# A change to a kernel

A Trainium2 kernel in raw Bass for eight cores. Each change is traced through the code before it is run; then its result is given, and at the end why.

## The inputs

From the reference program:

~~~python
kernel_name = 'mk_macaron_d1_jaxref_4096_70c49c'
~~~

The reference program's inputs, by name, type and shape, before any split over the cores:

~~~text
L0_attn_x: float32 [2, 4096, 4096]
L0_attn_Wq: float32 [4096, 4096]
L0_attn_Wk: float32 [128, 4096]
L0_attn_Wv: float32 [128, 4096]
L0_attn_Wo: float32 [4096, 4096]
L0_ffn_W_base: float32 [4096, 4096]
L0_ffn_b_base: float32 [4096]
L0_ffn_W_router: float32 [8, 4096]
L0_ffn_A: float32 [8, 16, 4096]
L0_ffn_B: float32 [8, 4096, 16]
~~~

## The kernel

This version passes the check below. Parts that the changes do not touch are left out, as marked.

~~~python
import numpy as np
import concourse.bass as bass
import concourse.mybir as mybir
from concourse.bass_utils import run_bass_kernel_spmd
from collections import deque
from contextlib import ExitStack
F32 = mybir.dt.float32
BF16 = mybir.dt.bfloat16
AX = mybir.AxisListType
ALU = mybir.AluOpType
ACT = mybir.ActivationFunctionType
D = 4096
NC = 32
H = 32
DH = 128
OWN = 1024
# ... lines 17 to 21 left out
PE, ACE, DVE, POOL, SP = "tensor", "scalar", "vector", "gpsimd", "sync"
ENGS = (SP, POOL, ACE, DVE, PE)
class Prog:
# ... lines 25 to 27 left out
    def emit(self, e, fn, waits=(), inc=True):
        self.ops[e].append((fn, tuple(t for t in waits if t is not None), e if inc else None, 1))
        if inc:
            self.cnt[e] += 1
        return (e, self.cnt[e])
    def dma(self, e, sem, out, in_, waits=()):
        self.cnt.setdefault(sem, 0)
        self.cnt[sem] += 16
        self.ops[e].append((lambda q, o=out, i=in_: q.dma_start(out=o, in_=i),
                            tuple(t for t in waits if t is not None), sem, 16))
        return (sem, self.cnt[sem])
    def drain(self, e=DVE):
        self.ops[e].append((lambda v: v.drain(), (), None, 0))
    def now(self, e):
        return (e, self.cnt[e]) if self.cnt[e] else None
def resh(ap, shape):
    names = [chr(97 + i) for i in range(len(shape))]
    return ap.rearrange("p (" + " ".join(names) + ") -> p " + " ".join(names),
                        **{n: s for n, s in zip(names, shape)})
class Region:
    def __init__(self, t, off, words):
        self.t, self.off, self.end = t, off, off + words
    def f32(self, words, shape=None):
        o = self.off
        self.off += words
        assert self.off <= self.end, (self.off, self.end)
        ap = self.t[:, o:o + words]
        return resh(ap, shape) if shape else ap
    def bf16(self, n, shape=None):
        ap = self.f32((n + 1) // 2).bitcast(BF16)
        return resh(ap, shape) if shape else ap
    def sub(self, words):
        o = self.off
        self.off += words
        assert self.off <= self.end, (self.off, self.end)
        return Region(self.t, o, words)
    def again(self):
        return Region(self.t, self.off, self.end - self.off)
def build():
    nc = bass.Bass("TRN2", target_bir_lowering=False, dynamic_dma_scratch_size=2048)
    dt = lambda n, s, d=F32, k="ExternalInput": nc.dram_tensor(n, s, d, kind=k).ap()
    xp_h = dt("xp", [12, 128, NC * 128])
    xr_h = dt("xr", [3, NC, 128, 512])
    wb_h = dt("wb", [NC, 128, D])
    wq_h = dt("wq", [NC, 128, D])
    wo_h = dt("wo", [NC, 128, D])
    wk_h = dt("wk", [128, D])
    wv_h = dt("wv", [128, D])
    wa_h = dt("wa", [128, D])
    wr_h = dt("wr", [128, NC * 8])
    bs_h = dt("bs", [128, D])
    bb_h = dt("bb", [128, NC])
# ... lines 80 to 84 left out
    out_h = dt("out", [2, NC, 128, 512], F32, "ExternalOutput")
    x1h = dt("x1h", [3, NC, 128, 512], F32, "Internal")
    x2h = dt("x2h", [2, NC, 128, 512], F32, "Internal")
    ctx = ExitStack()
    E = ctx.enter_context
    arena = E(nc.sbuf_tensor("arena", [128, AW], F32))
    PS = E(nc.psum_tensor("PS", [128, 4096], F32))
    bank = lambda b: PS[:, b * 512:(b + 1) * 512]
    bankh = lambda b: PS[:, b * 512:(b + 1) * 512].bitcast(BF16)
    pr = Prog()
    root = Region(arena, 0, AW)
    cst = root.sub(1488)
    XCR = [root.sub(8192) for _ in range(3)]
    OR = root.sub(16384)
    WR = [root.sub(2048) for _ in range(3)]
    SGR = root.sub(4096)
    KVR = root.sub(4096)
    xc = [r.again().bf16(NC * 512, (NC, 512)) for r in XCR]
    wring = [r.bf16(NC * 128, (NC, 128)) for r in WR]
    hslot = [w[:, hf * 16:hf * 16 + 16, :] for w in wring for hf in range(2)]
    stg_r = SGR.again()
    stg = [stg_r.f32(2048) for _ in range(2)]
# ... lines 107 to 117 left out
    rst = cst.f32(NC * 8)
# ... lines 119 to 122 left out
    m1 = cst.f32(4)
    m2 = cst.f32(4)
# ... lines 125 to 129 left out
    msb = [cst.f32(128) for _ in range(2)]
    o1 = OR.again()
    ring_r = o1.sub(4736)
    ring4 = [ring_r.again().f32(4096)[:, k * 1024:(k + 1) * 1024] for k in range(4)]
    ring4 += [KVR.again().f32(4096)[:, k * 1024:(k + 1) * 1024] for k in range(4)]
    ring4 += [None] * 4 + [XCR[2].again().f32(8192)[:, k * 1024:(k + 1) * 1024] for k in range(8)]
# ... lines 136 to 138 left out
    f1 = dict(ar=f_ar,
              acc1=o1.f32(1536), acc2=o1.f32(1536))
    bbr = o1.sub(2048)
    f1["bb"] = bbr.again().bf16(D)
    kt = [bbr.f32(512) for _ in range(2)]
    csb = [bbr.f32(512) for _ in range(2)]
    hwr = o1.sub(768)
    f1["hw"] = hwr.bf16(EXT)
    rhr = o1.sub(1536)
    f1["rh"] = rhr.again().f32(1536)
    tabh = [rhr.f32(512) for _ in range(2)]
    xsr = o1.sub(2048)
    f1["xs"] = [xsr.f32(512) for _ in range(4)]
    tmr = o1.sub(1024)
    csr = [tmr.f32(512) for _ in range(2)] + csb
    sqr = o1.sub(1024)
    f1["sqs"] = [sqr.again().f32(1024)[:, k * 512:(k + 1) * 512] for k in range(2)]
    vTb = [sqr.bf16(512) for _ in range(2)]
    OT = OR.again().bf16(2 * H * 512, (2, H, 512))
# ... lines 158 to 178 stand in the diff
    krb = kvr.bf16(EXT)
    vext = kvr.bf16(NKC * 130, (NKC, 130))
    tab = [[kvr.f32(512) for _ in range(2)] for _ in range(2)]
    att = XCR[2].again()
    sgb = [att.bf16(3072) for _ in range(2)]
    rt1 = [att.f32(512) for _ in range(2)]
    rt2 = [att.f32(512) for _ in range(2)]
    qrb = [att.bf16(512) for _ in range(2)]
    utm = [att.f32(128) for _ in range(8)]
    obf = [att.bf16(128) for _ in range(8)]
    usm = [att.f32(16) for _ in range(2)]
    x2v = XCR[2].again().f32(8192)
    xbuf = [KVR.again().f32(4096), x2v[:, 0:4096], x2v[:, 4096:8192], SGR.again().f32(4096)]
# ... lines 192 to 199 left out
    def load_half(src, dst, tile=None, hf=0):
        k = stg_n[0] % 2
        stg_n[0] += 1
        assert all(q[0] != k for q in stg_q)
        stg_q.append((k, pr.dma(SP, "stg%d" % k, stg[k], src, [stg_free[k]]), dst, tile, hf))
    hfree = deque()
    def cast_half(extra=None, parts=1):
        k, g, dst, tile, hf = stg_q.pop(0)
        ws = [g, extra]
        if dst is None:
            n, toks = hfree.popleft()
            dst = hslot[n]
            ws += toks
            if hf is None:
                tile["n"].append(n)
            else:
                wt_done[tile]["w"][hf] = dst
                wt_done[tile]["n"][hf] = n
        elif tile is not None and tile >= 3 and hf == 0:
            free = wt_done[tile - 3].get("end")
            assert free is not None, tile
            ws.append(free)
        s3 = resh(stg[k], (16, 128))
        n = 16 // parts
        c = None
        for j in range(parts):
            c = pr.emit(ACE, lambda a, d=dst[:, j * n:(j + 1) * n, :], s=s3[:, j * n:(j + 1) * n, :]:
                        a.activation(d, s, ACT.Copy), ws if j == 0 else [])
        stg_free[k] = c
        if hf is None:
            tile["tok"].append(c)
        elif tile is not None:
            wt_done[tile]["tok"][hf] = c
        return c
    def stage(src, dst, extra=None, parts=1):
        load_half(src, dst, None, 0)
        return cast_half(extra, parts)
    wt_n = [0]
    wt_done = {}
    def wload(src, half=None, k=None):
# ... lines 240 to 244 left out
        for hf in ((0, 1) if half is None else (half,)):
            load_half(src[:, hf * 2048:(hf + 1) * 2048], w[:, hf * 16:(hf + 1) * 16, :], k, hf)
        return k
    def hload(src):
        k = wt_n[0]
        wt_n[0] += 1
        wt_done[k] = {"tok": [None, None], "w": [None, None], "n": [None, None]}
        for hf in range(2):
            load_half(src[:, hf * 2048:(hf + 1) * 2048], None, k, hf)
        return k
    def hend(k, tok):
        d = wt_done[k]
        for n in d.get("n", (2 * (k % 3), 2 * (k % 3) + 1)):
            hfree.append((n, [tok]))
    def wcast():
        cast_half()
        cast_half()
    def wtile(src, parts=1, half=None, k=None):
        k = wload(src, half, k)
        for _ in ((0, 1) if half is None else (half,)):
            cast_half(None, parts)
        return k
    g_n = [0]
    bank_free = {}
    def kpart(wk, rhs_t, rdy=(), stop=False, chunks=range(NC), g=None, per=None):
        w = wt_done[wk]["w"]
        tk = wt_done[wk]["tok"]
        if g is None:
# ... lines 273 to 275 left out
        tok = None
        for n, c in enumerate(chunks):
            ws = []
            if n == 0:
                ws = [tk[0], bank_free.get(b)] + list(rdy)
# ... lines 281 to 285 left out
            if per is not None:
# ... lines 287 to 289 left out
    def aphase_piece(f, xct, p, rdy, lo=None):
        b = 4 + p // 2
        o = (p % 2) * 256
        tok = None
        for c in range(NC):
            ws = list(rdy) + [ar_free[p // 2]] if c == 0 else []
            tok = pr.emit(PE, lambda t, c=c, b=b, o=o, p=p: t.matmul(
                bank(b)[:, o:o + 136], xct[:, c, p * 128:(p + 1) * 128], f["ar"][:, c, :],
# ... lines 298 to 300 left out
    def rcolumn(f, t, r_tok, b6_free):
        rh = f["rh"][:, t * 512:(t + 1) * 512]
        tok = None
        for p in range(4):
            tok = pr.emit(PE, lambda q, p=p: q.matmul(
                bank(6)[:, p:p + 1], rh[0:1, p * 128:(p + 1) * 128], one1[0:1, 0:1],
                start=True, stop=True), [r_tok, b6_free, c_set] if p == 0 else [], p == 3)
        return pr.emit(ACE, lambda a: a.activation(rcol, bank(6)[:, 0:4], ACT.Copy), [tok, gt["d"]])
    def gating(f, t, a_tok, rc):
        arv = resh(PS[:, 4 * 512:6 * 512], (4, 256))
        pr.emit(DVE, lambda v: v.tensor_copy(ltm, arv[:, :, 128:136]), [a_tok])
        pr.drain()
        pr.emit(DVE, lambda v: v.reduce_max(m1, ltm, axis=AX.X))
        pr.drain()
        b8 = lambda x: x.unsqueeze(2).broadcast_to([128, 4, 8])
        pr.emit(DVE, lambda v: v.tensor_tensor(eq1, ltm, b8(m1), ALU.is_equal))
        pr.drain()
        pr.emit(DVE, lambda v: v.scalar_tensor_tensor(msk, eq1, -1e30, ltm, ALU.mult, ALU.add))
        pr.drain()
        pr.emit(DVE, lambda v: v.reduce_max(m2, msk, axis=AX.X))
        pr.drain()
        pr.emit(DVE, lambda v: v.tensor_tensor(eq2, msk, b8(m2), ALU.is_equal))
        pr.emit(DVE, lambda v: v.tensor_tensor(dm, m1, m2, ALU.subtract))
        pr.drain()
        d = pr.emit(DVE, lambda v: v.tensor_tensor(dm, dm, rcol, ALU.mult), [rc])
        pr.emit(ACE, lambda a: a.activation(p1, dm, ACT.Sigmoid, scale=2.0), [d])
        return pr.emit(ACE, lambda a: a.activation(p2, dm, ACT.Sigmoid, scale=-2.0))
    def gated(f, t, s):
        arv = resh(PS[:, 4 * 512:6 * 512], (4, 256))
# ... lines 330 to 332 left out
        pr.drain()
        pr.emit(DVE, lambda v: v.tensor_tensor(eq1, eq1, eq2, ALU.add))
        pr.drain()
        h4 = resh(hwt, (4, 8, 16))
        tok = None
        for p in range(4):
            tok = pr.emit(DVE, lambda v, p=p: v.tensor_tensor(
                h4[:, p], resh(arv[:, p, 0:128], (8, 16)),
# ... lines 341 to 343 left out
    def gtrans(f, t, tok):
# ... lines 345 to 350 left out
        hw = pr.emit(ACE, lambda a: a.activation(
            f["hw"][:, t * 512:(t + 1) * 512], bankh(4)[:, 0:512], ACT.Copy), [tp])
        ar_free[0], ar_free[1] = hw, tok
        return hw
    def bpart(f, of, t, g, hw_tok):
        return pr.emit(PE, lambda q, b=g % 4: q.matmul(
            bank(b), f["bb"][:, of * 128:(of + 1) * 128], f["hw"][:, t * 512:(t + 1) * 512],
            start=False, stop=True), [hw_tok])
    ev_n = [0]
    xs_ld = {}
    xs_free = [[] for _ in range(4)]
    st_tok = {}
    def load_xs(f, n, src, extra=()):
        k = n % 4
        xs_ld[n] = pr.dma(SP, "xs%d" % k, f["xs"][k], src, list(xs_free[k]) + list(extra))
# ... lines 366 to 372 stand in the diff
        j = n % 2
        xs = f["xs"][k]
# ... lines 375 to 381 stand in the diff
            pr.drain()
            ev = pr.emit(DVE, lambda v: v.scalar_tensor_tensor(
# ... lines 384 to 390 stand in the diff
        st = pr.dma(POOL, "st%d" % k, dst, xs, [ev])
        st_tok[(kind, of, t)] = st
        free = [st]
        s = f["sqs"][j]
        if stat == "late":
            sb = s.bitcast(BF16)
            pr.emit(ACE, lambda a: a.activation(sb[:, 0:512], xs, ACT.Copy), [ev, sqs_free[j]])
            sq = pr.emit(ACE, lambda a: a.activation(sb[:, 512:1024], xs, ACT.Square))
            late.setdefault((kind, t), []).append((sb, sq, j))
            free.append(sq)
        elif stat:
            a1 = f["acc1"][:, t * 512:(t + 1) * 512]
            a2 = f["acc2"][:, t * 512:(t + 1) * 512]
            sq = pr.emit(ACE, lambda a: a.activation(s, xs, ACT.Square), [ev, sqs_free[j]])
            p = pr.emit(POOL, lambda q: q.tensor_tensor(a1, a1, xs, ALU.add), [ev, acc_tok.get((kind, t))])
            q2 = pr.emit(POOL, lambda q: q.tensor_tensor(a2, a2, s, ALU.add), [sq])
            acc_tok[(kind, t)] = q2
            sqs_free[j] = q2
            free += [p, sq]
        xs_free[k] = free
        return ev
    late = {}
    def stat_mm(f, kind, t, n, bm_, bs_, ws=()):
        if n == 0:
            for src, b in ((f["acc1"], bm_), (f["acc2"], bs_)):
                pr.emit(PE, lambda q, b=b, s_=src[:, t * 512:(t + 1) * 512]: q.matmul(
                    bank(b), onesf, s_, start=True, stop=False), [acc_tok[(kind, t)]] + list(ws), False)
        sb, sq, j = late[(kind, t)][n]
        pr.emit(PE, lambda q: q.matmul(bank(bm_), onesb, sb[:, 0:512], start=False, stop=(n == 2)), [sq], False)
        tok = pr.emit(PE, lambda q: q.matmul(bank(bs_), onesb, sb[:, 512:1024], start=False, stop=(n == 2)))
        sqs_free[j] = tok
        return tok
    def stat_end(f, t, bm_, bs_, tok):
        a1 = f["acc1"][:, t * 512:(t + 1) * 512]
        a2 = f["acc2"][:, t * 512:(t + 1) * 512]
        pr.emit(ACE, lambda a: a.activation(a1, bank(bm_), ACT.Copy), [tok])
# ... lines 427 to 447 stand in the diff
            return hslot[self.d["n"][k]]
        def s1(self, ws=()):
            self.t1 = pr.emit(DVE, lambda v: v.tensor_tensor(self.sw[0], self.w(0), self.w(1), ALU.add),
                              self.d["tok"][0:2] + list(ws))
        def s23(self, ws=()):
            pr.drain()
            self.t2 = pr.emit(DVE, lambda v: v.tensor_tensor(self.sw[1], self.sw[0], self.w(2), ALU.subtract),
                              self.d["tok"][2:3] + list(ws))
            self.t3 = pr.emit(DVE, lambda v: v.tensor_tensor(self.w(0), self.w(2), self.w(0), ALU.subtract))
        def s4(self, ws=()):
            pr.drain()
            self.t4 = pr.emit(DVE, lambda v: v.tensor_tensor(self.sw[2], self.w(3), self.sw[1], ALU.subtract),
                              self.d["tok"][3:4] + list(ws))
    ps_n = [0]
    pt_free = [None]
    def product(w, r, ws, low=()):
        b = ps_n[0] % 6
        ps_n[0] += 1
        tok = None
        for c in range(16):
            last = c == 15 and not low
            tok = pr.emit(PE, lambda q, c=c, last=last: q.matmul(
                bank(b), w[:, c, :], r[:, c, :], start=(c == 0), stop=last),
                [bank_free.get(b)] + list(ws) if c == 0 else [], last)
# ... lines 472 to 478 stand in the diff
        lo, hi = slice(0, 16), slice(16, 32)
# ... lines 480 to 512 stand in the diff
    SLOT = (0, 1, 2, 0, 1, 2, 0, 1, 0, 3, 0, 3)
    def load_piece(i):
        k = SLOT[i]
        for hf in range(2):
            ex = [stg_free[hf]] if k == 3 else [xb_free[k]]
            xp_ld[(i, hf)] = pr.dma(SP, "xp%d%s" % (k, "ab"[hf]), xbuf[k][:, hf * 2048:(hf + 1) * 2048],
                                    xp_h[i][:, hf * 2048:(hf + 1) * 2048], ex)
    msb_free = [None, None]
# ... lines 521 to 526 left out
    def xsl(i, hf=None):
        t, p = i // 4, i % 4
        cs = slice(0, NC) if hf is None else slice(hf * 16, hf * 16 + 16)
        return xc[t][:, cs, p * 128:(p + 1) * 128]
    def piece_cast(i):
        k = SLOT[i]
        for hf in range(2):
            x = resh(xbuf[k], (NC, 128))[:, hf * 16:hf * 16 + 16, :]
            cast_tok[(i, hf)] = pr.emit(ACE, lambda a, x=x, hf=hf: a.activation(xsl(i, hf), x, ACT.Copy),
                                        [xp_ld[(i, hf)]] + ([xb_free[1], xb_free[2]] if i == 8 else []))
    def piece_mean(i):
        mm = None
# ... lines 539 to 546 left out
        pr.drain()
        k = SLOT[i]
        ctr_tok[i] = xb_free[k] = pr.emit(DVE, lambda v: v.tensor_tensor(
            xsl(i), resh(xbuf[k], (NC, 128)), msb[j].unsqueeze(1).broadcast_to([128, NC, 128]), ALU.subtract))
        if k == 3:
            stg_free[0] = stg_free[1] = ctr_tok[i]
    def piece_ag(i):
# ... lines 554 to 556 left out
        tok = None
        for c in range(NC):
            ws = [ctr_tok[i], ar_tok, ar_free[p // 2], b7_free[0]] if c == 0 else []
            pr.emit(PE, lambda q, c=c: q.matmul(
                bank(b)[:, o:o + 136], xsl(i)[:, c, :], f1["ar"][:, c, :],
# ... lines 562 to 566 left out
    def rchain(f, t, src, tok):
        rh = f["rh"][:, t * 512:(t + 1) * 512]
        ln = pr.emit(ACE, lambda a: a.activation(rh, src, ACT.Ln, bias=eps4, scale=4.0), [tok, c_set])
        return ln, pr.emit(ACE, lambda a: a.activation(rh, rh, ACT.Exp, scale=-0.5), [ln])
# ... lines 571 to 574 left out
    def gate_a(t):
        G = resh(bank(7), (4, 128))
        D4 = resh(f_dg, (4, 128))
# ... lines 578 to 580 left out
        pr.drain()
        vc = pr.emit(DVE, lambda v: v.reduce_sum(f_vc, D4, axis=AX.X))
        ln = pr.emit(ACE, lambda a: a.activation(rcol, f_vc, ACT.Ln, bias=eps4, scale=4.0 / D), [vc, gt["d"]])
        rc = pr.emit(ACE, lambda a: a.activation(rcol, rcol, ACT.Exp, scale=-0.5), [ln])
        gate["s"] = gating(f1, t, ap_tok[4 * t + 3], rc)
    def gate_b(t):
        mm = pr.emit(PE, lambda q: q.matmul(bank(6), onesf, f_dg, start=True, stop=True),
                     [gate["dg"], b6_free[0]])
        dg_free[0] = mm
        b6_free[0], rh_ok[t] = rchain(f1, t, bank(6), mm)
    def gate_c(t):
        gate["hw"] = gated(f1, t, gate["s"])
    def gate_d(t):
        hw = gtrans(f1, t, gate["hw"])
        hw_tok[t] = (ACE, max(hw[1], bb_tok[1], rh_ok[t][1]))
# ... lines 596 to 600 left out
    c_cst = pr.dma(SP, "cst", rst, wr_h)
# ... lines 602 to 607 left out
    pr.ops[POOL].append((lambda q: q.drain(), (memz,), None, 0))
    W = {}
    W[0] = wtile(wb_h[0])
# ... lines 611 to 620 left out
    pr.emit(ACE, lambda a: a.activation(f1["ar"][:, :, 128:136], resh(rst, (NC, 8)), ACT.Copy), [c_cst])
    stage(wa_h[:, 0:2048], f1["ar"][:, 0:16, 0:128])
    ar_tok = stage(wa_h[:, 2048:4096], f1["ar"][:, 16:32, 0:128])
    load_piece(4)
    piece_cast(4)
    W[1] = wtile(wb_h[1])
    load_piece(5)
    piece_cast(5)
    W[2] = wtile(wb_h[2])
# ... lines 630 to 638 left out
    def f1_k(of, t, rdy=(), per=None):
        g, tok = kpart(W[of], xc[t], rdy, per=per)
# ... lines 641 to 643 left out
        of, t, g = pend.pop(0)
        mm = bpart(f1, of, t, g, hw_tok[t] if of < 3 else None)
# ... lines 646 to 648 left out
    def first(of, t, per=None):
# ... lines 650 to 679 left out
    for _ in range(3):
# ... lines 681 to 697 left out
    for _ in range(3):
# ... lines 699 to 709 left out
    def pair_load(key, src, t, c, slot, slot_key, waits):
        rg_ld[key] = pr.dma(SP, "rg%s" % slot_key, slot, src[t, c:c + 2].rearrange("c p n -> p c n"),
                            [rg_free.get(slot_key)] + list(waits))
# ... lines 713 to 730 left out
        for _ in range(k):
# ... lines 732 to 747 left out
    def cs_load(t, j, waits=()):
        cs = csr[2 * j:2 * j + 2]
        pr.dma(SP, "cs%d" % j, cs[0], cos_h[t], [cs_free[j]] + list(waits))
        cs_ld[t] = pr.dma(SP, "cs%d" % j, cs[1], sin_h[t])
    def x1_center(k):
        for _ in range(k):
# ... lines 754 to 767 left out
    for _ in range(3):
        f1_b()
    for of in range(3, 29):
# ... lines 771 to 783 left out
    def f1_late(t, n, ws=()):
        return stat_mm(f1, "ffn", t, n, MB[t][0], MB[t][1], ws)
    def f1_last(of, t, per=None):
        g, tok = kpart(W[of], xc[t], (), per=per)
        mm = bpart(f1, of, t, g, None)
# ... lines 789 to 802 left out
    g, tok, mm = f1_last(29, 2)
    f1_lev(29, 2, g, mm)
    g, tok, mm = f1_last(30, 2, at(18, lambda: f1_late(2, 0, stat_ws)))
    f1_lev(30, 2, g, mm)
    g, tok, mm = f1_last(31, 2, at(18, lambda: f1_late(2, 1)))
    f1_lev(31, 2, g, mm)
    xdone[2] = tok
    g, tok, mm = f1_last(29, 0, at(18, lambda: f1_late(2, 2)))
# ... lines 811 to 813 left out
    g, tok, mm = f1_last(30, 0, at(18, lambda: f1_late(0, 0, stat_ws)))
    x1_center(4)
    f1_lev(30, 0, g, mm)
    g, tok, mm = f1_last(31, 0, at(18, lambda: f1_late(0, 1)))
# ... lines 818 to 820 left out
    g, tok, mm = f1_last(29, 1, at(18, lambda: f1_late(0, 2)))
# ... lines 822 to 827 left out
    g, tok, mm = f1_last(30, 1)
# ... lines 829 to 835 left out
    g, tok, mm = f1_last(31, 1, at(18, lambda: f1_late(1, 0, c2_end)))
# ... lines 837 to 847 left out
    def tables(t, j):
# ... lines 849 to 853 left out
        dst = tabh if t == 2 else tab[t]
        pr.emit(DVE, lambda v: v.tensor_tensor(dst[0], cs[0], a2, ALU.mult), [ld, evac_end, r2_tok[t]])
        cs_free[j] = tab_tok[t] = pr.emit(DVE, lambda v: v.tensor_tensor(dst[1], cs[1], a2, ALU.mult))
        pr.drain()
        return dst
    st_all = [st_tok[("ffn", 31, t)] for t in range(3)] + [st_tok[("ffn", 30, 1)], st_tok[("ffn", 29, 1)]]
    def rope(src, tb, dst, t1, t2, eng, ws, wadd=()):
# ... lines 861 to 863 left out
        if eng == DVE:
            pr.drain()
# ... lines 866 to 869 left out
    def kv_mm(t, which, per=None):
# ... lines 871 to 873 left out
        tok = None
# ... lines 875 to 930 left out
    bank_free[0] = kv_free[0]
    kv_mm(0, 0)
    v_evac(2)
    bank_free[1] = kv_free[1]
# ... lines 935 to 944 left out
    NU = 2 * H
    q_pe = {}
# ... lines 947 to 950 left out
    cmb = {}
    tp_pe = {}
    o_ev = {}
    sb_n = [0]
    sb_free = {}
# ... lines 956 to 958 left out
        h, hf = u // 2, u % 2
# ... lines 960 to 962 left out
        tok = None
# ... lines 964 to 973 left out
        q_pe[u] = tok
# ... lines 975 to 991 left out
    def score(u, k):
        hf = u % 2
# ... lines 994 to 996 left out
        tok = None
# ... lines 998 to 1006 left out
        sb_free[b] = sc_ev[(u, k)] = pr.emit(ACE, lambda a: a.activation(
            sgb[u % 2][:, k * 512:(k + 1) * 512], bank(b), ACT.Sigmoid, scale=SCALE),
            [tok, av_end.get(u - 2)])
    def av(u, p):
        hf = u % 2
        b = 5 + p % 2
        base = 2 * (p // 2)
        tok = None
        for i in range(6):
# ... lines 1016 to 1019 left out
            if i == 0:
                ws = [sc_ev[(u, 5)], cmb.get((u, p - 2)) if p >= 2 else cmb.get((u - 1, p + 2))] + kv_done
# ... lines 1022 to 1027 left out
    def combine(u, w):
        hf = u % 2
# ... lines 1030 to 1033 left out
        pr.emit(DVE, lambda v: v.reduce_sum(resh(sm[:, 0:4], (2, 2)), win, axis=AX.X), [u_pe[(u, 2 * w + 1)]])
        pr.drain()
        pr.emit(DVE, lambda v: v.reciprocal(sm[:, 4:8], sm[:, 0:4]))
        pr.drain()
        m = pr.emit(DVE, lambda v: v.tensor_tensor(sm[:, 8:12], sm[:, 4:8], a01[:, 2 * Q:2 * Q + 4], ALU.mult),
                    [t1_done.get((u - 1, w))])
        pr.drain()
        m2 = resh(sm[:, 8:12], (2, 2))
        pr.emit(DVE, lambda v: v.tensor_tensor(sm[:, 12:14].unsqueeze(2), m2[:, :, 0:1], m2[:, :, 1:2], ALU.add))
        t1 = []
        for i in range(2):
            t = pr.emit(ACE, lambda a, i=i: a.activation(
                utm[4 * w + i], bank(5 + i)[:, 0:128], ACT.Copy, scale=sm[:, 8 + 2 * i:9 + 2 * i]),
                [m, cmb.get((u - 1, 2 * w + i))])
            t1.append(t)
        t1_done[(u, w)] = t1[1]
        pr.drain()
        for i in range(2):
# ... lines 1052 to 1054 left out
            pr.emit(DVE, lambda v, U=U, t1a=t1a, t2a=t2a, i=i: v.scalar_tensor_tensor(
                t2a, U[:, 130:258], sm[:, 12 + i:13 + i], t1a, ALU.mult, ALU.add), [t1[i]])
            pr.drain()
            cmb[(u, 2 * w + i)] = pr.emit(DVE, lambda v, U=U, t2a=t2a, ob=ob, i=i: v.scalar_tensor_tensor(
                ob, U[:, 260:388], sm[:, 9 + 2 * i:10 + 2 * i], t2a, ALU.mult, ALU.add), [tp_pe.get(u - 2)])
    t1_done = {}
    def trans(u):
        h, hf = u // 2, u % 2
        tp = None
        for p in range(4):
            tp = pr.emit(PE, lambda q, p=p: q.transpose(
                bankh(7)[:, p * 128:(p + 1) * 128], obf[(u % 2) * 4 + p], idb),
                [cmb[(u, 3)], o_ev.get(u - 1), b7v[0]] if p == 0 else [], p == 3)
        tp_pe[u] = tp
        o_ev[u] = pr.emit(ACE, lambda a: a.activation(OT[:, hf, h, :], bankh(7)[:, 0:512], ACT.Copy),
                          [tp] + o_ws)
    o_ws = []
    def slot(u, filler):
        if u < NU:
            q_rope(u)
        def per(c):
            if u >= 1 and u - 1 < NU:
# ... lines 1077 to 1086 left out
            if u >= 2 and u - 2 < NU and c == 8:
                trans(u - 2)
            if u < NU and c in SC_AT:
# ... lines 1090 to 1104 left out
    kv_done = [(DVE, max(v for _, v in kv_done))]
    o_ws = kv_done + st_all + [pr.now(POOL), pr.now(ACE), pr.now(SP)]
    o_ws = [x for x in o_ws if x is not None]
    WT = {}
    wo_g = {}
    def wo_k(of, t, rdy=(), per=None, chunks=range(NC), g=None):
        return kpart(WT[of], OT[:, t], rdy, stop=True, chunks=chunks, g=g, per=per)
    for u in range(NU):
        h, hf = u // 2, u % 2
        if u == NU - 1:
# ... lines 1115 to 1117 left out
        elif h + 2 - H < 2:
            WT[h + 2 - H] = wtile(wo_h[h + 2 - H], parts=2, half=hf, k=WT.get(h + 2 - H))
        slot(u, lambda per, u=u: q_mm(u + 1, per))
    WT[1] = wtile(wo_h[1], parts=2, half=1, k=WT[1])
    WT[2] = wload(wo_h[2])
    bank_free[0] = None
    bank_free[1] = None
    u = NU - 1
    g_n[0] = 0
    def fill_a(per):
        rd = [o_ev[NU - 4], q_ev[NU - 2]]
        wo_g[(0, 0)] = kpart(WT[0], OT[:, 0], rd, stop=False, chunks=range(0, 31), g=0, per=per)
# ... lines 1130 to 1141 stand in the diff
                                              start=False, stop=True), [tok])
    mm00 = last_h(0, 0, o_ev[NU - 2])
    trans(NU - 1)
    acc_free = [att_pe, pr.now(DVE)]
    z = pr.emit(DVE, lambda v: v.memset(f2["acc1"], 0.0), [att_pe])
    z = pr.emit(DVE, lambda v: v.memset(f2["acc2"], 0.0))
    pr.ops[POOL].append((lambda q: q.drain(), (z,), None, 0))
# ... lines 1149 to 1155 stand in the diff
    xs_ld.clear()
    for k in range(4):
        xs_free[k] = [q_all]
    wpos = {ot: n for n, ot in enumerate(worder)}
    f2order = []
    def wo_load(n):
        if n < len(worder):
            of, t = worder[n]
            load_xs(f2, n, x1h[t, of])
    for n in range(4):
        wo_load(n)
    evac(f2, "wo", 0, 0, 0, mm00, x2h[0, 0])
    wo_load(4)
    g_n[0] = 2
    bank_free[2] = sb_free[2]
    bank_free[3] = sb_free[3]
    wo_first = [True]
    def wo_group(of, t):
        g, mm = wo_k(of, t, [sb_free[2], sb_free[3]] if g_n[0] < 4 else [])
        evac(f2, "wo", of, t, g, mm, x2h[t, of])
        wo_load(wpos[(of, t)] + 4)
        return mm
    up = XCR[0].again().f32(8192)
    x2s = [up[:, 4096 + k * 1024:4096 + (k + 1) * 1024] for k in range(4)]
    up2 = XCR[2].again().f32(8192)
    x2s += [up2[:, k * 1024:(k + 1) * 1024] for k in range(8)]
    upo = OR.again().f32(8192)
# ... lines 1183 to 1188 left out
    xc3 = [xc[0], xc[2]]
# ... lines 1190 to 1193 left out
    att_ws = [tp_pe[NU - 1], o_ev[NU - 1], pr.now(DVE), q_rb[NU - 1], q_all]
    def x2_slot(n):
        k = n if n < 12 else 12 + (n - 12) % 8
        return k, resh(x2s[k], (2, 512))
    def x2_load(k):
        for _ in range(k):
            n = x2_n[0]
            if n >= len(x2_seq):
                return
# ... lines 1203 to 1209 stand in the diff
            n = x2_done[0]
            t, c = x2_seq[n]
            sk, sl = x2_slot(n)
            ws = []
            if n >= 8:
                ws += [rg_free["x%d" % k] for k in range(4)]
            if n >= 16:
                ws += [rg_free["x%d" % k] for k in range(4, 12)]
            eng = POOL if n % 4 == 3 else DVE
            o = xc3[t][:, c:c + 2, :]
            mean = bank(MB2[t][0]) if eng == DVE else f2["acc1"][:, t * 512:(t + 1) * 512]
            ctr3[(t, c)] = ctr3[(t, c + 1)] = rg_free["x%d" % sk] = pr.emit(
                eng, lambda v, o=o, sl=sl, mean=mean: v.tensor_tensor(
                    o, sl, mean.unsqueeze(1).broadcast_to([128, 2, 512]), ALU.subtract),
                [rg_ld[n], bm2[t]] + ws)
            x2_done[0] += 1
            while 20 <= x2_n[0] < len(x2_seq) and x2_n[0] - 8 <= n:
                x2_load(1)
    def f2_late(t, n, ws=()):
        return stat_mm(f2, "wo", t, n, MB2[t][0], MB2[t][1], ws)
    def stat2_done(t, tok):
        bm2[t], bv2[t] = stat_end(f2, t, MB2[t][0], MB2[t][1], tok)
    g, mm = wo_k(1, 0, [sb_free[2], sb_free[3], o_ev[NU - 2]])
    mm01 = last_h(1, 1, o_ev[NU - 1])
    hend(WT[0], mm01)
    cast_half()
    cast_half()
    WOP[0].load(2)
    WOP[0].load(3)
    evac(f2, "wo", 0, 1, 1, mm01, x2h[1, 0])
    wo_load(5)
    evac(f2, "wo", 1, 0, g, mm, x2h[0, 1])
    wo_load(6)
    hend(WT[1], wo_group(1, 1))
    cast_half()
    cast_half()
# ... lines 1246 to 1261 stand in the diff
        nxt = WOP[n + 1] if n + 1 < len(WOP) else None
        nn = WOP[n + 2] if n + 2 < len(WOP) else None
        def cast_a():
            cast_half()
            cast_half()
            if nxt is not None:
                nxt.load(2)
                nxt.load(3)
            else:
                WT[28] = hload(wo_h[28])
        def cast_b():
            cast_half()
            cast_half()
            if nn is not None:
                nn.load(0)
                nn.load(1)
            elif nxt is not None:
# ... lines 1279 to 1304 stand in the diff
    def wo_last(of, t, per=None):
        g, mm = wo_k(of, t, (), per=per)
        return g, mm
    def wo_lev(of, t, g, mm):
        evac(f2, "wo", of, t, g, mm, x2h[t, of], "late")
        wo_load(wpos[(of, t)] + 4)
    g, mm = wo_last(29, 0)
    wo_lev(29, 0, g, mm)
    g, mm = wo_last(30, 0, at(18, lambda: f2_late(0, 0, b2_ws)))
    wo_lev(30, 0, g, mm)
    g, mm = wo_last(31, 0, at(18, lambda: f2_late(0, 1)))
    wo_lev(31, 0, g, mm)
    o0_done = mm
    x2_load(8)
    g, mm = wo_last(29, 1, at(18, lambda: f2_late(0, 2)))
    hend(WT[29], mm)
# ... lines 1321 to 1324 left out
    WF[1] = hload(wb_h[1])
    g, mm = wo_last(30, 1, at(18, lambda: f2_late(1, 0, b2_ws)))
    hend(WT[30], mm)
    x2_center(5)
    wo_lev(30, 1, g, mm)
    wcast()
    WF[2] = hload(wb_h[2])
    g, mm = wo_last(31, 1, at(18, lambda: f2_late(1, 1)))
    o1_done = mm
    hend(WT[31], mm)
# ... lines 1335 to 1341 stand in the diff
    def rchain2(t):
        rh = f2["rh"][:, t * 512:(t + 1) * 512]
        a2 = f2["acc2"][:, t * 512:(t + 1) * 512]
        ln = pr.emit(ACE, lambda a: a.activation(rh, a2, ACT.Ln, bias=eps4, scale=4.0), [bv2[t]])
# ... lines 1346 to 1352 stand in the diff
        if n < len(forder):
            of, t = forder[n]
            load_xs(f2, base_n + n, x2h[t, of], [st_tok[("wo", of, t)]])
    for n in range(4):
        f2_load(n)
    pend2 = []
    def f2_k(of, t, chase=False, per=None):
        g, tok = None, None
        if chase:
            w = wt_done[WF[of]]["w"]
            tk = wt_done[WF[of]]["tok"]
# ... lines 1364 to 1366 left out
            for c in range(NC):
                ws = [ctr3[(t, c)]]
                if c == 0:
                    ws += [tk[0], bank_free.get(b)]
                if c == 16:
                    ws += [tk[1]]
                tok = pr.emit(PE, lambda q, c=c, b=b: q.matmul(
                    bank(b), w[c // 16][:, c % 16, :], xc3[t][:, c, :], start=(c == 0), stop=False), ws, c == NC - 1)
                if per is not None:
                    per(c)
        else:
            g, tok = kpart(WF[of], xc3[t], per=per)
        pend2.append((of, t, g))
        return tok
    def f2_b():
        of, t, g = pend2.pop(0)
        mm = bpart(f2, of, t, g, hw2[t] if of < 3 else None)
        evac(f2, "ffn", of, t, g, mm, out_h[t, of], stat=False)
        f2_load(fpos[(of, t)] + 4)
        return mm
# ... lines 1387 to 1392 stand in the diff
        at_ = aphase_piece(f2, xc3[0], p, [ar2_tok])
    f2_k(1, 0)
    rc2 = rcolumn(f2, 0, r0, None)
    b6_free[0] = rc2
    g2 = gated(f2, 0, gating(f2, 0, at_, rc2))
    x2_center(6)
    f2_k(2, 0)
    hw2[0] = gtrans(f2, 0, g2)
    r1 = rchain2(1)
    x2_center(7)
    FP = [Pair(wb_h, o, sw_f2) for o in range(4, 32, 2)]
    hend(WF[0], f2_k(0, 1, True))
    wcast()
    FP[0].load(0)
    FP[0].load(1)
    for _ in range(3):
# ... lines 1409 to 1417 stand in the diff
    g2 = gated(f2, 1, gating(f2, 1, at_, rc2))
    ar_end = at_
    hend(WF[1], f2_k(1, 1))
    cast_half()
# ... lines 1422 to 1429 stand in the diff
    FP[1].load(0)
    FP[1].load(1)
    hw2[1] = gtrans(f2, 1, g2)
    FP[0].s1([ar_end, r1])
    f2_k(3, 0)
    pend2.insert(0, pend2.pop())
# ... lines 1436 to 1451 stand in the diff
        def cast_a():
            if nxt is not None:
                cast_half()
                cast_half()
                nxt.load(2)
                nxt.load(3)
        def cast_b():
            if nxt is not None:
                cast_half()
                cast_half()
            if nn is not None:
                nn.load(0)
                nn.load(1)
        def low(k, o=p.o):
            lw = (f2["bb"][:, o * 128:(o + 1) * 128], f2["bb"][:, (o + 1) * 128:(o + 2) * 128],
# ... lines 1467 to 1474 stand in the diff
        def mk(e):
            def run(eng):
                seen = {}
                for fn, waits, sem, by in pr.ops[e]:
                    for (we, wv) in waits:
                        if we == e and e in (PE, DVE):
                            continue
                        if wv > 0 and seen.get(we, -1) < wv:
# ... lines 1483 to 1485 left out
                    if sem is not None:
                        ins.then_inc(sems[sem], by)
                if e == POOL:
# ... lines 1489 to 1492 left out
        block.gpsimd(mk(POOL))
        block.scalar(mk(ACE))
# ... lines 1495 to 1509 left out
def kernel(L0_attn_x, L0_attn_Wq, L0_attn_Wk, L0_attn_Wv, L0_attn_Wo,
           L0_ffn_W_base, L0_ffn_b_base, L0_ffn_W_router, L0_ffn_A, L0_ffn_B):
    x = np.asarray(L0_attn_x, np.float32)
    B, S, _ = x.shape
    f = lambda a: np.asarray(a, np.float32)
    wr = f(L0_ffn_W_router)
    shared = dict(
        wb=_tiles(f(L0_ffn_W_base)),
        wq=_tiles(f(L0_attn_Wq)),
        wo=_tiles(f(L0_attn_Wo)),
# ... lines 1520 to 1524 left out
        bb=np.ascontiguousarray(f(L0_ffn_b_base).reshape(NC, 128).T),
# ... lines 1526 to 1530 left out
    for c in range(8):
        b, qc = c // 4, c % 4
        q0 = qc * OWN
        lo, hi = q0 - 256, q0 + OWN + 256
        xe = np.zeros((EXT, D), np.float32)
        slo, shi = max(0, lo), min(S, hi)
        xe[slo - lo:shi - lo] = x[b, slo:shi]
        perm = np.concatenate([np.arange(256, 1280), np.arange(0, 256), np.arange(1280, 1536)])
        xs = xe[perm]
        pos = np.clip(np.arange(lo, hi), 0, S - 1)[perm]
        cos, sin = _rope_tables(pos)
        s2 = np.empty((DH, EXT), np.float32)
        s2[0:64] = -sin.T[0:64]
        s2[64:128] = sin.T[64:128]
        p0 = (lo + np.arange(NKC) * 128)
# ... lines 1546 to 1555 left out
        m.update(
            xp=np.ascontiguousarray(xs.reshape(12, 128, NC, 128).transpose(0, 3, 2, 1)).reshape(12, 128, NC * 128),
            xr=np.ascontiguousarray(xs.reshape(3, 512, NC, 128).transpose(0, 2, 3, 1)),
            cosx=np.ascontiguousarray(cos.T.reshape(128, 3, 512).transpose(1, 0, 2)),
# ... lines 1560 to 1562 left out
        in_maps.append(m)
    res = run_bass_kernel_spmd(nc, in_maps, core_ids=list(range(8)))
    out = np.empty((B, S, D), np.float32)
    for c in range(8):
        b, qc = c // 4, c % 4
        o = np.asarray(res.results[c]["out"]).reshape(2, D, 512)
        out[b, qc * OWN:qc * OWN + 512, :] = o[0].T
        out[b, qc * OWN + 512:(qc + 1) * OWN, :] = o[1].T
    ctx.close()
    return out
~~~

## The check

Each version is built for the chip and then run in the instruction-level simulator with its race detector on. The run must end, and the outputs must be finite and agree with the reference within bounds. A version can fail by a data race, a semaphore race, a deadlock, NaN or inf, wrong values, a read of memory that it has not written, or a refusal by the build. The simulator fills memory that was never written with NaN and refuses most reads of bytes that still belong to an earlier tile.

## Change 1, to the kernel above

~~~diff
--- before.py
+++ after.py
@@ -158,21 +158,22 @@
     ring2 = [OR.again().f32(8192)[:, k * 512:(k + 1) * 512] for k in range(16)]
     x1r = XCR[1].again()
     f2 = dict(ar=x1r.bf16(NC * 136, (NC, 136)), bb=x1r.bf16(D),
-              xs=[x1r.f32(512) for _ in range(4)], hw=x1r.bf16(OWN))
+              xs=[x1r.f32(512) for _ in range(4)], hwf=x1r.f32(512))
+    f2["hw"] = f2["hwf"].bitcast(BF16)
     tmp2 = x1r.f32(1024)
     kv2 = KVR.again()
     f2.update(acc1=kv2.f32(1024), acc2=kv2.f32(1024), sqs=[kv2.f32(512) for _ in range(2)],
               rh=kv2.f32(1024))
     xt_wo = [XCR[k].again().bf16(NC * 512, (2, 16, 512))[:, j] for k in (0, 2) for j in range(2)]
     xt_f2 = [OR.again().bf16(2 * NC * 512, (4, 16, 512))[:, j] for j in range(4)]
-    w_ar = XCR[1].again().sub(2176)
-    sw_ar = [w_ar.bf16(2048, (16, 128)) for _ in range(2)]
     w_bb = XCR[1].again()
     w_bb.off += 2176
-    sw_wo = sw_ar + [w_bb.bf16(2048, (16, 128))]
-    pt_wo = [w_bb.f32(512) for _ in range(2)] + [tmp2[:, 0:512]]
+    sw_wo = [w_bb.bf16(2048, (16, 128)) for _ in range(2)] + [f2["rh"].bitcast(BF16).rearrange(
+        "p (a b) -> p a b", a=16)]
+    pt_wo = [tmp2[:, 0:512], tmp2[:, 512:1024], f2["hwf"]]
+    w_ar = XCR[1].again().sub(2176)
     w_ac = KVR.again()
-    sw_f2 = sw_ar + [w_ac.bf16(2048, (16, 128))]
+    sw_f2 = [w_ar.bf16(2048, (16, 128)), w_ac.bf16(2048, (16, 128)), w_ar.bf16(2048, (16, 128))]
     pt_f2 = [w_ac.f32(512) for _ in range(2)] + [f2["sqs"][0]]
     bbd = tmp2.bitcast(BF16)
     kvr = KVR.again()
@@ -366,7 +367,7 @@
     acc_tok = {}
     tmp_free = [None, None]
     sqs_free = [None, None]
-    def evac(f, kind, of, t, g, mm, dst, stat=True, b=None, add=None):
+    def evac(f, kind, of, t, g, mm, dst, stat=True, b=None, add=None, aw=None):
         n = ev_n[0]
         ev_n[0] += 1
         k = n % 4
@@ -375,7 +376,7 @@
         b = g % 4 if b is None else b
         if kind == "ffn":
             if add is not None:
-                pr.emit(DVE, lambda v: v.tensor_tensor(bank(b), bank(b), add, ALU.add), [mm])
+                pr.emit(DVE, lambda v: v.tensor_tensor(bank(b), bank(b), add, ALU.add), [mm, aw])
                 pr.drain()
             pr.emit(DVE, lambda v: v.tensor_tensor(
                 bank(b), bank(b), f["rh"][:, t * 512:(t + 1) * 512], ALU.mult), [mm, xs_ld[n]])
@@ -384,7 +385,7 @@
                 xs, bank(b), bh[:, of:of + 1], xs, ALU.add, ALU.add))
         else:
             if add is not None:
-                pr.emit(DVE, lambda v: v.tensor_tensor(xs, xs, add, ALU.add), [xs_ld[n]])
+                pr.emit(DVE, lambda v: v.tensor_tensor(xs, xs, add, ALU.add), [xs_ld[n], aw])
                 pr.drain()
             ev = pr.emit(DVE, lambda v: v.tensor_tensor(xs, bank(b), xs, ALU.add), [mm, xs_ld[n]])
         bank_free[b] = ev
@@ -427,21 +428,23 @@
         m = pr.emit(ACE, lambda a: a.activation(a2, bank(bm_), ACT.Square))
         v = pr.emit(DVE, lambda v: v.tensor_tensor(a2, bank(bs_), a2, ALU.subtract), [m])
         return m, v
-    def tsums(T, X, j, ws=(), t3=None):
+    def tsums(T, X, j, ws=(), ks=(0, 1, 2, 3)):
         a, b = slice(4 * j, 4 * j + 4), slice(16 + 4 * j, 20 + 4 * j)
         B11, B12, B21, B22 = X[0][:, a], X[1][:, a], X[0][:, b], X[1][:, b]
-        e3 = DVE if t3 is None else t3
-        n3 = pr.emit(e3, lambda v: v.tensor_tensor(T[2][:, a], B22, B12, ALU.subtract), ws)
-        pr.emit(DVE, lambda v: v.tensor_tensor(T[0][:, a], B12, B11, ALU.subtract), ws)
-        pr.drain()
-        pr.emit(DVE, lambda v: v.tensor_tensor(T[1][:, a], B22, T[0][:, a], ALU.subtract))
-        pr.drain()
-        return pr.emit(DVE, lambda v: v.tensor_tensor(T[3][:, a], B21, T[1][:, a], ALU.subtract)), n3
+        T1, T2, T3, T4 = [t[:, a] for t in T]
+        tok = None
+        for k in ks:
+            o, p, q = ((T1, B12, B11), (T2, B22, T1), (T3, B22, B12), (T4, B21, T2))[k]
+            if k in (1, 3):
+                pr.drain()
+            tok = pr.emit(DVE, lambda v, o=o, p=p, q=q: v.tensor_tensor(o, p, q, ALU.subtract), ws)
+        return tok
     class Pair:
         def __init__(self, src, o, sw):
             self.o, self.sw = o, sw
             self.q = [src[o + 1][:, 0:2048], src[o + 1][:, 2048:4096], src[o][:, 0:2048], src[o][:, 2048:4096]]
             self.d = {"n": [], "tok": []}
+            self.m3 = None
         def load(self, k):
             load_half(self.q[k], None, self.d, None)
         def w(self, k):
@@ -472,7 +475,7 @@
         for lw, lr in low:
             tok = pr.emit(PE, lambda q, lw=lw, lr=lr: q.matmul(bank(b), lw, lr, start=False, stop=True))
         return b, tok
-    def pair(p, X, T, pt, ev, low=None, nxt=None, casts=(None, None), ws=()):
+    def pair(p, X, T, pt, ev, low=None, nxt=None, casts=(None, None), t_tok=None):
         low = low or (lambda k: [])
         d = p.d
         s1, u2, u3 = pt
@@ -480,33 +483,35 @@
         def add(o, b, m, x, ws=()):
             bank_free[b] = pr.emit(DVE, lambda v: v.tensor_tensor(o, bank(b), x, ALU.add), [m] + list(ws))
             pr.drain()
-        b1, m1 = product(p.w(2), X[0][:, lo], [d["tok"][2]] + list(ws))
+        b1, m1 = product(p.w(2), X[0][:, lo], [d["tok"][2]])
         hfree.append((d["n"][2], [m1, p.t3]))
         c1 = bank_free[b1] = pr.emit(ACE, lambda a: a.activation(s1, bank(b1), ACT.Copy), [m1, pt_free[0]])
         casts[0]()
-        b6, m6 = product(p.sw[1], T[1], [p.t2])
-        add(u2, b6, m6, s1, [c1])
+        b2, m2 = product(p.w(3), X[0][:, hi], [d["tok"][3]], low(0))
+        p.s4([p.m3])
+        hfree.append((d["n"][3], [m2, p.t4]))
+        ev(p.o, 0, b2, m2, s1, c1)
+        b6, m6 = product(p.sw[1], T[1], [p.t2, t_tok])
+        add(u2, b6, m6, s1)
+        pt_free[0] = bank_free[b6]
         b5, m5 = product(p.sw[0], T[0], [p.t1], low(2))
         if nxt is not None:
             nxt.s1([m5])
+        casts[1]()
         b7, m7 = product(p.w(0), T[2], [p.t3])
         hfree.append((d["n"][0], [m7]))
         add(u3, b7, m7, u2)
         add(u2, b5, m5, u2)
-        b2, m2 = product(p.w(3), X[0][:, hi], [d["tok"][3]], low(0))
-        hfree.append((d["n"][3], [m2, p.t4]))
         ev(p.o + 1, 1, b5, m5, u3)
-        casts[1]()
-        if nxt is not None:
-            nxt.s23([m6])
         b4, m4 = product(p.w(1), T[3], [], low(1))
         hfree.append((d["n"][1], [m4]))
-        pt_free[0] = ev(p.o, 0, b2, m2, s1)
+        if nxt is not None:
+            nxt.s23([m6, p.t4])
+        ev(p.o + 1, 0, b4, m4, u3)
         b3, m3 = product(p.sw[2], X[1][:, hi], [p.t4], low(3))
-        ev(p.o + 1, 0, b4, m4, u3)
         ev(p.o, 1, b3, m3, u2)
         if nxt is not None:
-            nxt.s4([m3])
+            nxt.m3 = m3
         return m3
     xp_ld = {}
     xb_free = [None] * 4
@@ -1130,12 +1135,19 @@
     slot(u, fill_a)
     wcast()
     WOP = [Pair(wo_h, o, sw_wo) for o in range(3, 27, 2)]
-    WOP[0].load(0)
-    WOP[0].load(1)
+    pr.emit(ACE, lambda a: a.activation(f2["ar"][:, :, 128:136], resh(rst, (NC, 8)), ACT.Copy), [q_pe[NU - 1]])
+    load_half(wa_h[:, 0:2048], f2["ar"][:, 0:16, 0:128])
+    load_half(wa_h[:, 2048:4096], f2["ar"][:, 16:32, 0:128])
+    for j in range(2):
+        tsums(xt_wo, [OT[:, 0], OT[:, 1]], j, [q_pe[NU - 1], o_ev[NU - 4]], (0, 1))
     def fill_b(per):
         rd = [o_ev[NU - 3], q_ev[NU - 1]]
         wo_g[(0, 1)] = kpart(WT[0], OT[:, 1], rd, stop=False, chunks=range(0, 31), g=1, per=per)
     slot(NU, fill_b)
+    cast_half(q_pe[NU - 1])
+    ar2_tok = cast_half()
+    WOP[0].load(0)
+    WOP[0].load(1)
     att_pe = av_end[NU - 1]
     def last_h(t, g, tok):
         return pr.emit(PE, lambda q: q.matmul(bank(g), wring[WT[0] % 3][:, 31, :], OT[:, t, 31, :],
@@ -1149,7 +1161,7 @@
     sqs_free[0] = sqs_free[1] = z
     q_all = q_pe[NU - 1]
     worder = [(of, t) for of in range(3) for t in range(2)]
-    worder += [x for o in range(3, 27, 2) for x in ((o + 1, 1), (o, 0), (o + 1, 0), (o, 1))]
+    worder += [x for o in range(3, 27, 2) for x in ((o, 0), (o + 1, 1), (o + 1, 0), (o, 1))]
     worder += [(of, t) for of in (27, 28) for t in range(2)]
     worder += [(of, t) for t in range(2) for of in range(29, 32)]
     ev_n[0] = 0
@@ -1203,7 +1215,7 @@
             t, c = x2_seq[n]
             sk, sl = x2_slot(n)
             pair_load(n, x2h, t, c, sl, "x%d" % sk, [st_tok[("wo", c, t)], st_tok[("wo", c + 1, t)]] +
-                      (sw_end[0:1] if n < 12 else [o0_done]))
+                      ([w_end] if n < 12 else [o0_done]))
             x2_n[0] += 1
     def x2_center(k):
         for _ in range(k):
@@ -1246,16 +1258,17 @@
     WOP[1].load(0)
     WOP[1].load(1)
     xo = [OT[:, 0], OT[:, 1]]
-    for j in range(3):
-        tsums(xt_wo, xo, j, att_ws)
+    tsums(xt_wo, xo, 2, att_ws)
+    tsums(xt_wo, xo, 3, [o_ev[NU - 1]], (0, 1))
+    WOP[0].s1()
     wo_group(2, 0)
-    WOP[0].s1([z])
     WOP[0].s23()
-    tsums(xt_wo, xo, 3, [o_ev[NU - 1]])
+    for j in (0, 1, 3):
+        t_tok = tsums(xt_wo, xo, j, att_ws, (2, 3))
     hend(WT[2], wo_group(2, 1))
-    WOP[0].s4()
-    def ev_wo(of, t, b, mm, add):
-        tok = evac(f2, "wo", of, t, None, mm, x2h[t, of], True, b, add)
+    bank_free[4], bank_free[5] = sb_free[4], cmb[(NU - 1, 3)]
+    def ev_wo(of, t, b, mm, add, aw=None):
+        tok = evac(f2, "wo", of, t, None, mm, x2h[t, of], True, b, add, aw)
         wo_load(wpos[(of, t)] + 4)
         return tok
     for n, p in enumerate(WOP):
@@ -1279,26 +1292,15 @@
                 WT[27] = hload(wo_h[27])
             else:
                 WT[29] = hload(wo_h[29])
-        w_end = pair(p, xo, xt_wo, pt_wo, ev_wo, None, nxt, (cast_a, cast_b),
-                     [sb_free[4], pr.now(DVE), pr.now(ACE)] if n < 2 else [])
-    sw_end = [w_end, pr.now(DVE)]
+        w_end = pair(p, xo, xt_wo, pt_wo, ev_wo, None, nxt, (cast_a, cast_b), t_tok)
     for of in (27, 28):
         wcast()
-        if of == 27:
-            x2_load(12)
-            pr.emit(ACE, lambda a: a.activation(f2["ar"][:, :, 128:136], resh(rst, (NC, 8)), ACT.Copy), sw_end)
-            dst, src = f2["ar"][:, :, 0:128], wa_h
-        else:
-            dst, src = resh(f2["bb"], (NC, 128)), bs_h
-        for hf in range(2):
-            load_half(src[:, hf * 2048:(hf + 1) * 2048], dst[:, hf * 16:hf * 16 + 16])
+        WT[of + 3] = hload(wo_h[of + 3])
+        x2_load(2)
         wo_group(of, 0)
-        cast_half(sw_end[0])
-        bb2_tok = cast_half()
-        if of == 27:
-            ar2_tok = bb2_tok
-        WT[of + 3] = hload(wo_h[of + 3])
+        x2_load(2)
         hend(WT[of], wo_group(of, 1))
+        x2_load(2)
     wcast()
     WF = {0: hload(wb_h[0])}
     b2_ws = [bank_free[4], bank_free[5], cmb[(NU - 1, 2)], cmb[(NU - 1, 3)], o_ev[NU - 1]]
@@ -1335,7 +1337,8 @@
     x2_center(5)
     wo_lev(31, 1, g, mm)
     wcast()
-    WF[3] = hload(wb_h[3])
+    for hf in range(2):
+        load_half(bs_h[:, hf * 2048:(hf + 1) * 2048], resh(f2["bb"], (NC, 128))[:, hf * 16:hf * 16 + 16])
     x2_center(3)
     hw2 = {}
     rh_tok = {}
@@ -1346,7 +1349,7 @@
         rh_tok[t] = pr.emit(ACE, lambda a: a.activation(rh, rh, ACT.Exp, scale=-0.5), [ln])
         return rh_tok[t]
     forder = [(0, 0), (1, 0), (2, 0), (3, 0), (0, 1), (1, 1), (2, 1), (3, 1)]
-    forder += [x for o in range(4, 32, 2) for x in ((o + 1, 1), (o, 0), (o + 1, 0), (o, 1))]
+    forder += [x for o in range(4, 32, 2) for x in ((o, 0), (o + 1, 1), (o + 1, 0), (o, 1))]
     fpos = {ot: n for n, ot in enumerate(forder)}
     base_n = ev_n[0]
     def f2_load(n):
@@ -1387,6 +1390,9 @@
     f2_k(0, 0, True, at(18, lambda: f2_late(1, 2)))
     stat2_done(1, box["tok"])
     r0 = rchain2(0)
+    cast_half(w_end)
+    bb2_tok = cast_half()
+    WF[3] = hload(wb_h[3])
     x2_center(3)
     ar_free[0], ar_free[1] = bv2[0], bv2[1]
     for p in range(4):
@@ -1409,9 +1415,7 @@
         f2_b()
     x_all = [ctr3[(t, c)] for t in range(2) for c in range(NC)]
     x_all = [(e, max(v for q, v in x_all if q == e)) for e in (DVE, POOL)] + [o1_done]
-    t3_tok = None
-    for j in range(2):
-        _, t3_tok = tsums(xt_f2, xc3, j, x_all, POOL)
+    tsums(xt_f2, xc3, 0, x_all)
     for p in range(4):
         at_ = aphase_piece(f2, xc3[1], p, [])
     rc2 = rcolumn(f2, 1, r1, b6_free[0])
@@ -1422,8 +1426,8 @@
     cast_half()
     FP[0].load(2)
     FP[0].load(3)
-    for j in range(2, 4):
-        _, t3_tok = tsums(xt_f2, xc3, j, x_all, POOL)
+    for j in range(1, 4):
+        t_tok = tsums(xt_f2, xc3, j)
     hend(WF[2], f2_k(2, 1))
     cast_half()
     cast_half()
@@ -1436,16 +1440,16 @@
     for _ in range(4):
         f2_b()
     FP[0].s23()
-    FP[0].s4()
     b4 = resh(f2["bb"], (16, 256))
     pr.emit(DVE, lambda v: v.tensor_tensor(
         resh(bbd, (16, 128)), b4[:, :, 0:128], b4[:, :, 128:256], ALU.subtract), [bb2_tok])
     hend(WF[3], f2_k(3, 1))
     f2_b()
-    def ev_f2(of, t, b, mm, add):
-        tok = evac(f2, "ffn", of, t, None, mm, out_h[t, of], False, b, add)
+    def ev_f2(of, t, b, mm, add, aw=None):
+        tok = evac(f2, "ffn", of, t, None, mm, out_h[t, of], False, b, add, aw)
         f2_load(fpos[(of, t)] + 4)
         return tok
+    bank_free[4] = bank_free[5] = hw2[1]
     for n, p in enumerate(FP):
         nxt = FP[n + 1] if n + 1 < len(FP) else None
         nn = FP[n + 2] if n + 2 < len(FP) else None
@@ -1467,8 +1471,7 @@
                   f2["bb"][:, (o + 1) * 128:(o + 2) * 128], bbd[:, o * 64:(o + 2) * 64])[k]
             t = k // 2
             return [(lw, f2["hw"][:, t * 512:(t + 1) * 512])]
-        pair(p, xc3, xt_f2, pt_f2, ev_f2, low, nxt, (cast_a, cast_b),
-             [hw2[1], t3_tok, pr.now(DVE)] if n < 2 else [])
+        pair(p, xc3, xt_f2, pt_f2, ev_f2, low, nxt, (cast_a, cast_b), t_tok)
     sems = {s: E(nc.semaphore("s_" + s)) for s in pr.cnt}
     finals = [("st%d" % k, pr.cnt["st%d" % k]) for k in range(4)]
     with nc.Block() as block:
~~~

### Trace

1. Hunks in order.
- Layout: `hw` becomes `hwf` bitcast; `sw_wo`, `pt_wo`, `sw_f2` are placed anew.
- `evac`: gains `aw`, a wait on the first add.
- `tsums`: takes `ks`, all on DVE. `Pair` gains `m3`.
- `pair`: products run M1, M2, M6, M5, M7, M4, M3; `s4` moves inside; `t_tok` replaces `ws`.
- Around `fill_b`: the f2 `ar` fill and part of the T sums come early.
- `worder` and `forder`: pair order changes.
- `x2_load`: waits `w_end`, in pieces of 2.
- WOP head: sums are split, `bank_free[4]`/`[5]` are set.
- Tail 27/28: the ar/bb fills are gone; bb moves into F2 before `WF[3]`.
- F2: T3 moves from POOL to DVE, `FP[0].s4()` goes, `bank_free[4]`/`[5]` are set.

2. Space. XCR[1] holds ar 2176 + bb 2048 + xs 2048 + hwf 512 + tmp2 1024 = 7808 of 8192 words. `w_bb` starts at 2176 and gives two 1024-word tiles, exactly bb. `f2["rh"]` is 1024 words, 2048 bf16, which splits as (16,128). `w_ar` gives two 1024-word tiles inside 2176. KVR: `sw_f2[1]` is acc1, `pt_f2` lies in acc2 and sqs[0]. `hwf` bitcast gives 1024 = OWN. No bound is crossed.

3. Early `ar`. The ACE write into XCR[1] waits `q_pe[NU - 1]`, the last q matmul, and PE matmuls complete in order, so xc[1] is dead. The staging queue is empty after `wcast()`; two `load_half` use both buffers, and both casts come before `WOP[0].load(0)`. In `cast_half`, dst is set and tile is None, so no slot is popped. The second cast has no q_pe wait but follows the first on ACE's FIFO. Does anything overwrite ar before `aphase_piece` reads it? sw_wo left it, xs, hwf and tmp2 lie beyond it, and `sw_f2[0]` is first written by `FP[0].s1([ar_end, r1])`. It survives.

4. Early sums. T1/T2 are in XCR[0], read last by q matmuls, and q_pe is waited. j=0,1 reads heads 0-7 and 16-23; `o_ev[NU - 4]` is unit 60, head 30, so ACE has written them. T3/T4 lie in XCR[2], attention scratch; these are written only under `att_ws`. Later coverage: j=2 in full, j=3 with (0,1), then (2,3) for j 0,1,3. Every T tile gets all four. T2 after T1 and T4 after T2 each have a drain, which matters because DVE self-waits are skipped.

5. Weight sums. `s1` writes sw0 from tok 0,1. `s23` drains, then sw1 and w0. `s4` drains, then sw2 = w3 - sw1, emitted before M3, which waits `p.t4`. For pair n+1, `nxt.s1([m5])` overwrites sw0 after its PE reader; `nxt.s23([m6, p.t4])` overwrites sw1 after M6 and after `s4`; `p.s4([p.m3])` overwrites sw2 after the previous M3. For WOP[0], m3 is None: sw2 is rh, formerly attention tables. DVE has already waited att_ws, with q_rb and the last PE tokens. The rope engine choice is in left-out lines.

6. Half slots. Six exist. Pair 0 starts with p holding 4 and WT[2]'s two free. M1 frees n2 (3 free), cast_a pops 2 (1), M2 and s4 free n3 (2), cast_b pops 2 (0). Then n0 and n1 are freed, giving 2 for the next pair: the same state in a middle pair. Could cast_b now run dry, since it precedes n0's release? The count is exactly two, so no. In the last WO pair cast_a casts 27, cast_b casts 28; the remaining two serve 29 in `wcast()`, and each `hend` frees two for 30 and 31. Slot tokens include DVE readers `p.t3` and `p.t4`. Tok indices hold: cast_a precedes nxt.s1, cast_b precedes nxt.s23.

7. Banks. Pair 0 uses 0,1,2,3,4,5,0. Bank 0 is reused after c1. Bank 4 first waits `sb_free[4]`. Bank 5 waits `cmb[(NU-1,3)]`, the last combine on DVE; each `cmb` op in it follows a wait on ACE's `t1[i]`, so both engines' reads of bank 5 are over. Bank b2 is freed by ev, b6 and b7 by add, b5 by its ev. 12 pairs make 84 products, so F2 starts at bank 0. There banks 4 and 5 wait hw2[1]: gtrans follows the gated DVE reads and ends with the ACE read of bank 4. The Trainium skill (PSUM page) says two engines on one bank and quadrant at once raise an error; these tokens separate them.

8. Scratch. s1 is written by ACE after `pt_free[0]`, the M6 add, and the earlier ev on DVE also precedes that add. DVE reads s1 first in `ev(p.o, 0, b2, m2, s1, c1)`, where `aw` is c1; the M6 add, with no c1 wait of its own, follows on the same queue. u2 = M1+M6, u3 = u2+M7, u2 += M5, with drains. Outputs are M1+M2, u3+M5, u3+M4, u2+M3: the sums of before. The ffn form adds into the bank with only one PSUM input.

9. Dropped `ws`. M1 reads OT lo; PE already waited `o_ev[NU - 1]` through `last_h(1, 1, ...)`. M6 waits t_tok, the final DVE sum, and M5, M7, M4 follow on PE. In F2, xc3 was waited chunk by chunk in the chase groups. Who covers `bbd`, formerly under `pr.now(DVE)`? Only low(3) uses it, in M3, which waits p.t4; s4 is now emitted after the bbd write. Closed by the move of s4 itself.

10. bb. `cast_half(w_end)`: the last M3 follows M5 and M6 on PE and waited t4, so sw_wo's readers on both engines are done. Staging is empty when bs is loaded, and bs is popped before `WF[3]` is loaded. PE reads bb after hw2, a later ACE token than bb2_tok. hwf as u3 is last read by DVE before gtrans writes hw.

11. F2 sums. `x_all` covers POOL centering plus o1_done before these sums write over OR; DVE self-waits are skipped, so the DVE centering is ordered by the drains in the `evac` calls of the three `f2_b()` before. Later j values carry no waits but sit on the same DVE queue. acc1, the mean that POOL reads, is overwritten by s23 after that wait. acc2 is read by r1, which s1 waits; rh is not touched by sw_f2.

12. Orders and loads. The ev order (o,0), (o+1,1), (o+1,0), (o,1) equals both lists, so xs prefetch matches. x2_load totals 12 before of=29 as earlier, none issued sooner; w_end covers the PE readers of all T tiles. Every wait names an already emitted token, so no cycle can form. Any use of `sw_end` in left-out lines cannot be seen; the printed ones are replaced.

13. Weighing: no fault was met. The riskiest new access is M3's read of bbd without the old DVE wait, closed by `[p.t4]`; next is bank 5's first product, closed by `cmb[(NU - 1, 3)]`. The forecast is that the version passes.

Verdict before the run: it passes the check (chance of passing: 86 in 100).

### Result

The version passed the check.

## Why change 1 passed

A near version failed with a data race:

~~~text
RaceCondition: Single-core race (core 0)
READ(arena) without proper synchronization with prior op WRITE(arena) which is DVE instruction #1572, but this READ is only synchronized with DVE instructions through #1571.
Prior Instruction I-8704 : DVE TensorTensor out=[dt.bfloat16@arena_set+15264:[[113568, 128], [1, 2048]]] in=[dt.bfloat16@arena_set+80800:[[113568, 128], [1, 2048]], dt.bfloat16@arena_set+7072:[[113568, 128], [1, 2048]]] op=AluOpType.subtract  update:S[s_vector]++1
[cut]
~~~

From that version to this one:

~~~diff
--- before.py
+++ after.py
@@ -436,5 +436,5 @@
         for k in ks:
             o, p, q = ((T1, B12, B11), (T2, B22, T1), (T3, B22, B12), (T4, B21, T2))[k]
-            if k == 1:
+            if k in (1, 3):
                 pr.drain()
             tok = pr.emit(DVE, lambda v, o=o, p=p, q=q: v.tensor_tensor(o, p, q, ALU.subtract), ws)
~~~

The easy place to break is the chain inside `tsums`: T2 = B22 - T1, then T4 = B21 - T2, both on DVE. `mk` skips DVE waits on DVE (`if we == e and e in (PE, DVE): continue`), so no DVE token can order them; here `pr.drain()` does. This version keeps it with `if k in (1, 3):`.

The near version drained only at `k == 1`. Its message names the write, DVE #1572. In bf16 units, output 15264 is XCR[0] at 2976 plus 8192 (T2) plus 4096 (j = 2). Inputs 80800 and 7072 are B22 from head 24 and T1 at j = 2. That is T2 in `tsums(xt_wo, xo, 2, att_ws)`, the first call that also builds T4. The drain before T2 covers instructions through #1571, matching the message. The reader is cut off; it is likely the T4 subtraction, with T3 issued between.

The rule comes from the code and message: the checker wants a drain or wait even with an op between. The Trainium skill's VectorE page says a DVE read-after-write needs a semaphore, yet measured that one intervening op removed the stale read. Harm from the near version on a chip is therefore unclear and was not run. Calls with `(2, 3)` read a T2 written earlier.

The trace in hindsight. Step 4 decided it: "T2 after T1 and T4 after T2 each have a drain, which matters because DVE self-waits are skipped". The near run shows exactly the second of those drains is needed. Step 13 ranked the `bbd` read and bank 5 above it, though the demonstrated weak point was the T2 to T4 drain. Recounts hold: 7808 of 8192 words, 84 products, 12 early `x2_load` pieces, and a slot count that returns to 2. The pass settles, for the simulator only, the doubts left on omitted lines: the rope engine choice in step 5 and other uses of `sw_end` in step 12.

To carry over. When a chain of sums is rewritten as a loop over step numbers on one DVE queue whose self-waits are skipped, check that every step reading an earlier step's result, even one two ops back, has a drain after that write.
